# A change to a kernel

A Trainium2 kernel in Tile. Each change is traced through the code before it is run; then its result is given, and at the end why.

## The kernel

This version passes the check below. Parts that the changes do not touch are left out, as marked.

~~~python
from contextlib import ExitStack
import concourse.bass as bass
import concourse.tile as tile
from concourse import mybir
from concourse.masks import make_identity
from concourse._compat import with_exitstack
F32 = mybir.dt.float32
AF = mybir.ActivationFunctionType
ALU = mybir.AluOpType
AX = mybir.AxisListType
PSUM = bass.MemoryType.PSUM
@with_exitstack
# ... lines 13 to 36 left out
):
    nc = tc.nc
    P = 128
    B, T, H = x.shape
    CT = context.shape[1]
    E, C3, RH = e_w1.shape
    KH = H // P
    NT = T // P
    RC = RH // P
    NE = E * RC
    NCH = NE + H // P
    G0 = E * RH
    R0 = G0 + H
    ED = E - 1
    NP = B // 2
    LN_EPS = 1e-5
    SCALE = float(H) ** -0.5
    const = ctx.enter_context(tc.tile_pool(name="const", bufs=1))
    dram = ctx.enter_context(tc.tile_pool(name="dram", bufs=2, space=bass.MemoryType.DRAM))
    setup = ctx.enter_context(tc.tile_pool(name="setup", bufs=2))
    xpool = ctx.enter_context(tc.tile_pool(name="xpool", bufs=2))
    npool = ctx.enter_context(tc.tile_pool(name="npool", bufs=2))
    work = ctx.enter_context(tc.tile_pool(name="work", bufs=2))
    hpool = ctx.enter_context(tc.tile_pool(name="hpool", bufs=1))
    psum = ctx.enter_context(tc.tile_pool(name="psum", bufs=1, space=PSUM))
    spare = []
    bank_of = {}
    def bank(i, name):
        ps = psum.tile([P, 512], F32, tag=f"b{i}", name=name)
        bank_of[ps.name] = i
        return ps
    def spares(*banks):
        spare[:] = banks
    def misc(name):
# ... lines 71 to 78 stand in the diff
    behind_t = const.tile([P, 1], F32, tag="behind_t", name="behind_t")
    def gpsimd_behind(column):
        nc.gpsimd.tensor_copy(behind_t, column)
    def load_table(func):
        nc.scalar.activation(warm_t, warm_t, func)
    x_sb = {}
    TB = 32
    NH = T // 2
    NJ = NH // TB
    SIDES = [(i, h) for i in range(2) for h in range(2)]
    def side(i, h):
        q = (2 * i + h) * TB
        return slice(q, q + TB)
    def tile_rows(rows, a, h):
        lo = h * NH + a * P
        return rows[lo : lo + P, :].rearrange("(j r) d -> r j d", r=TB)
    def load_x(b):
        x_sb[b] = xpool.tile([P, NT, H], F32, tag="x", name=f"x_{b}")
        j, a = b // 2, b % 2
        if j == 0:
            nc.sync.dma_start(x_sb[b], x[b].rearrange("(t p) d -> p t d", p=P))
            return
        for i, h in SIDES:
            nc.sync.dma_start(x_sb[b][side(i, h), :, :], tile_rows(x[2 * j + i], a, h))
    def load_x_blocks(b):
        S["xb", b] = xpool.tile([P, KH, T], F32, tag="xb", name=f"xb_{b}")
        load_blocks([S["xb", b][:, k, :] for k in range(KH)], x[b], 5 if b == B - 2 else 0)
    def rows_of(w):
# ... lines 107 to 126 stand in the diff
    rw, rw2, m0, rw_all, gamma_all = (
        scr[:, NL : NL + 3 * KH * E].rearrange("p (k e) -> p k e", e=E),
        scr[:, NL + P : NL + P + KH * TB].rearrange("p (k e) -> p k e", e=TB),
        scr[:, NL + 2 * P : NL + 2 * P + KH * B],
        scr[:, NL + 4 * P : NL + 4 * P + H * E].rearrange("p (d e) -> p d e", e=E),
        scr[:, NL + 4 * P + H * E : NL + 4 * P + H * E + H],
    )
    nc.vector.memset(eps_t, LN_EPS)
    nc.vector.memset(warm_t, 1.0)
    in_order = ExitStack()
    in_order.enter_context(tc.manual_schedule(engines={mybir.EngineType.Pool}))
    nc.gpsimd.memset(rows, 0.0)
# ... lines 139 to 141 left out
    for src, n in (
# ... lines 143 to 151 left out
    ):
        if src.shape[0] == B or NE < r < NE + 3 * KH:
            late_rows.append((rows[r : r + n, :], src))
# ... lines 155 to 168 left out
    S1, S2, S4 = range(3)
    def load_first(g, part):
        src, n = (e_w1[g], RH) if g < E else (gate_w1, H)
# ... lines 172 to 177 left out
    def load_anchor(g):
        src = e_w1[g] if g < E else gate_w1
        nc.sync.dma_start(wa[g], rows_of(src[anchor, :]))
    def combine(a, sums, add):
        (a11, a12), (a21, a22) = a
        s1, s2, s4 = sums
        add(s1, a21, a22, ALU.add)
        add(s2, s1, a11, ALU.subtract)
        add(a21, a11, a21, ALU.subtract)
        add(s4, a12, s2, ALU.subtract)
# ... lines 188 to 209 left out
    QB = 32
# ... lines 211 to 229 left out
        for _ in range(n):
            nc.tensor.matmul(ps_wake[0][:, :P], zeros, zeros, start=True, stop=True)
    def small_transposes():
        pt = bank(2, "pt_rows")
# ... lines 234 to 240 left out
    def transpose_context(d):
        for k in range(KH):
            pt = bank((2, 6)[k], f"pt_ctx_{d}_{k}")[:, : NX // 2 * P]
# ... lines 244 to 250 left out
    def transpose_weights(dst, w_sb, i, name):
        pt = bank(i, f"pt_{name}")
# ... lines 253 to 272 left out
        ps = bank(1, "ps_kq").rearrange("p (m n) -> p m n", n=H)
# ... lines 274 to 282 left out
        ps = bank(1 - m, f"ps_m_{m}")
# ... lines 284 to 289 left out
    def keep_keys(m):
        first = m0[:, m * B : (m + 1) * B]
# ... lines 292 to 298 left out
    def router_anchor():
        ps = bank(1, "ps_rb")
# ... lines 301 to 309 left out
        dst = rrow.rearrange("e (i j) -> e j i", i=2)
        src = ps[:ED, :B].rearrange("e (j i) -> e j i", i=2)
        nc.scalar.activation(dst, src, AF.Identity, bias=rb_c[:, 0:1])
# ... lines 313 to 345 left out
    def turned(ps, rows_of_k, weights, first):
        for k in range(KH):
            w = weights[:, k, :].rearrange("p (c i f) -> p i c f", i=P // QB, f=QB)
            for i in range(P // QB):
                dst = ps[i * QB : (i + 1) * QB, first : first + weights.shape[2] // (P // QB)]
                nc.tensor.matmul(
                    dst.rearrange("p (c f) -> p c f", f=QB), rows_of_k[:, k, :], w[:, i, :, :],
                    start=(k == 0), stop=(k == KH - 1),
                )
    def anchor_rows(g):
        ps = bank(3, "ps_ar_e")[:, : KH * QB]
        turned(ps, condT, wa[g], 0)
        ar[g] = setup.tile([P, KH * QB], F32, tag="ar", name="ar_e", bufs=1)
        nc.vector.transpose(ar[g], ps)
    def late_anchors():
        ps = bank(7, "ps_ar")
# ... lines 362 to 364 left out
        blocks = work.tile([P, KH, T], F32, tag="xg", name="ar_blocks", bufs=1)[:, 0, :]
        n = E * P + KH * QB
        nc.vector.transpose(blocks[:, :n], ps[:, :n])
        for g in range(E):
            ar[g] = blocks[:, g * P : (g + 1) * P]
        ar["b2"] = blocks[:, E * P : n]
    def anchor_columns(g):
        n = RC if g < E else KH
        cs = slice(g * RC, g * RC + n)
        nc.vector.tensor_tensor(
            abias[:, cs, :],
            ar[g].rearrange("p (c b) -> p c b", b=QB)[:, :, :B],
            b1_c[:, cs].unsqueeze(2).to_broadcast([P, n, B]),
            ALU.add,
# ... lines 379 to 384 stand in the diff
    ow_sb = const.tile([P, KH, H], F32, tag="ow_sb", name="ow_sb")
    gw2_sb = const.tile([P, KH, H], F32, tag="gw2_sb", name="gw2_sb")
    gw2s = const.tile([P, 3, P], F32, tag="gw2s", name="gw2s")
    w2 = {}
    def load_blocks(dst, src, halved=0):
        for k, plane in enumerate(dst):
            for i in range(P // TB):
                lo = k * P + i * TB
                n = NH if k * (P // TB) + i < halved else T
                for t in range(0, T, n):
                    nc.sync.dma_start(
                        plane[i * TB : (i + 1) * TB, t : t + n].rearrange("r (j c) -> r j c", c=TB),
# ... lines 397 to 403 stand in the diff
            block = xpool.tile([P, KH, RH], F32, tag="xb", name=f"w2_{e}")
            w2[e] = [block[:, k, :] for k in range(KH)]
        else:
            w2[e] = [
                work.tile([P, RH], F32, tag=tag, name=f"w2_{e}_{tag}", bufs=1) for tag in ("r11", "r12")
            ]
        load_blocks(w2[e], e_w2[e])
    def transpose_second(u):
        e, i = u // 2, 2 * (u % 2)
        if u == 0:
            w2["T"] = [
                work.tile([P, T], F32, tag="r22", name="w2T_0", bufs=1),
                work.tile([P, 2, NJ, TB], F32, tag="w", name="w2T_1", bufs=1).rearrange(
# ... lines 417 to 419 left out
        for k in range(KH):
            nc.vector.transpose(
                w2["T"][u % 2][:, k * H : (k + 1) * H], w2[e][k][:, i * P : (i + 2) * P]
            )
    def second_layer(u):
        e, i = u // 2, 2 * (u % 2)
        ps = bank((4, 6, 7, 3)[u % 4], f"ps_w2o_{u}")
        for d in range(2):
            for k in range(KH):
                c = k * H + d * P
                nc.tensor.matmul(
                    ps[:, d * H : (d + 1) * H], w2["T"][u % 2][:, c : c + P], ow_sb[:, k, :],
# ... lines 432 to 445 left out
        nc.vector.tensor_copy(b2o, ar["b2"].rearrange("p (i e) -> p i e", e=QB)[:, :, :E])
# ... lines 447 to 451 left out
    S = {}
# ... lines 453 to 484 left out
    def transpose_x(b):
        S["nxT", b] = npool.tile([P, KH, T], F32, tag="nxT", name=f"nxT_{b}")
        for k in range(KH):
            pt = misc(f"pt_x_{b}_{k}")
# ... lines 489 to 523 left out
    def regroup_x(b):
        xg = work.tile([P, KH, T], F32, tag="xg", name=f"xg_{b}", bufs=1)
        load_blocks([xg[:, k, :] for k in range(KH)], S["xd", b // 2][b % 2])
        S["xg", b] = xg
    def transpose_blocks(b):
        xg = S.pop(("xg", b))
        nxT = npool.tile([P, KH, T], F32, tag="nxT", name=f"nxT_{b}")
# ... lines 531 to 534 left out
    def combine_x(j, engine, ts=range(4)):
        b11, b21, b12, b22 = (S["nxT", 2 * j + i][:, k, :] for i in range(2) for k in range(KH))
        if 0 in ts:
            S["T", j] = work.tile([P, 3, T], F32, tag="T", name=f"T_{j}", bufs=1)
        t1, t2, t4 = (S["T", j][:, i, :] for i in range(3))
        t3 = b12
        for i, (dst, p, q) in enumerate(((t1, b12, b11), (t2, b22, t1), (t3, b22, b12), (t4, b21, t2))):
# ... lines 542 to 544 left out
        ps = misc(f"ps_s_{j}")
# ... lines 546 to 556 left out
    def exponents(j):
        ps = S.pop(("ps_s", j))
        w = work.tile([P, 2, NJ, TB], F32, tag="w", name=f"w_{j}", bufs=1)
        S["w", j] = w
        tokens = w.rearrange("p g j c -> p j g c")
# ... lines 562 to 590 left out
    def turn_weights(j):
        wT, w = work.tile([P, T], F32, tag="wT", name=f"wT_{j}", bufs=1), S["w", j]
# ... lines 593 to 636 left out
    def spread_probabilities(j):
# ... lines 638 to 645 left out
        S["pb", j] = work.tile([P, 2, 2, E, NH], F32, tag="pb", name=f"pb_{j}", bufs=1)
# ... lines 647 to 651 left out
    def by_side(flat):
        return flat.rearrange("p (h t) -> p h t", h=2)
    def value_weights(j, g, copy=nc.scalar.copy, whole=True):
# ... lines 655 to 660 left out
        ps = misc(f"ps_vw_{j}_{g}")[:, : n1 - n0]
# ... lines 662 to 676 left out
    JS = NP - 2
    late_v = {}
    def block_rows(n):
# ... lines 680 to 682 left out
        if n is None:
            (a11, a12), (a21, a22) = v
            s1, s2, s4, s3 = free
# ... lines 686 to 694 left out
    def block_columns(part):
        if part not in late_v:
            if part == 0:
                c0, n = 0, RH
                t4 = const.tile([P, RH], F32, tag="late_t4", name="late_t4")
                ts = ow_sb.rearrange("p k n -> p (k n)"), mr[:, :, : B // 2, :], t4
            else:
                c0, n = 2 * RH, RH // 2
                ts = ow_sb[:, 0, :], ow_sb[:, 1, :], mr[:, 0, : B // 2, :].rearrange("p b c -> p (b c)")
# ... lines 704 to 710 left out
    def late_difference(part, n):
        ((b11, b12), (b21, b22)), ts = block_columns(part)
        t1, t2, t4 = (t.rearrange("p k b c -> p k (b c)") if len(t.shape) > 3 else t for t in ts)
        dst, p, m = ((t1, b12, b11), (t2, b22, t1), (b12, b22, b12), (t4, b21, t2))[n]
# ... lines 715 to 717 left out
    def late_product(part, n, ps, start=False):
        ((b11, b12), (b21, b22)), ts = block_columns(part)
        t1, t2, t4 = (t.rearrange("p k b c -> p k (b c)") if len(t.shape) > 3 else t for t in ts)
        rhs = {1: b11, 2: b21, 3: b22, 4: t4, 5: t1, 6: t2, 7: b12}[n]
        product(like(ps, rhs), block_rows(n), rhs, start)
    def late_homes(part):
        (c0, n) = (0, RH) if part == 0 else (2 * RH, RH // 2)
        first, second = S["vw", JS], w1[:, KH, :]
        return [a[:, c0 + i * n : c0 + (i + 1) * n] for a in (first, second) for i in range(2)]
    def late_values(part, banks):
# ... lines 728 to 731 left out
        def first():
# ... lines 733 to 755 left out
    U, Z, Y = {}, {}, {}
    last_half, finished = {}, {}
    def product(ps, lhsT, rhs, start=False):
        return nc.tensor.matmul(ps, lhsT, rhs, start=start, stop=True, skip_group_check=not start)
    def half_product(ps, lhsT, rhs, half, start, ts):
        prior_half, prior = last_half.get(ps.name, (half, None))
        if prior_half == half or start:
            ins = product(ps[:, ts], lhsT, rhs, start)
        else:
# ... lines 765 to 769 left out
            group = f"half_{tag}_{finished[tag][1]}"
# ... lines 771 to 773 left out
            ins = product(ps[:, ts], lhsT, rhs, start)
# ... lines 775 to 778 left out
    def chunk(n, i, d):
        if n == 0:
            return S["hg", i, d]
        c = 2 * GROUPS[n] + d
        return S["h", i, c // RC][:, c % RC, :]
    def silu(j, n, i, d, src=None):
        c = 2 * GROUPS[n] + d
        h = chunk(n, i, d)
        nc.scalar.activation(
            h, h if src is None else src, AF.Silu, bias=abias[:, c, 2 * j + i : 2 * j + i + 1]
        )
    def add(n, i, d, part):
        h = chunk(n, i, d)
# ... lines 792 to 797 stand in the diff
        return nx_operands(j, n, which)[1:]
    def nx_operands(j, n, which):
        q = GROUPS[n]
        c = 2 * q
        A, Bx, T_ = S["nxT", 2 * j], S["nxT", 2 * j + 1], S["T", j]
        def a(k, d):
            return w1[:, k, (c + d) * P : (c + d + 1) * P]
        dst, lhsT, rhs = {
            1: (U, a(0, 0), A[:, 0, :]),
            2: (Y, a(1, 0), A[:, 1, :]),
            3: (Z, ws[:, S4, q, :], Bx[:, 1, :]),
# ... lines 809 to 813 left out
        return dst.get(n), lhsT, rhs
    def nx_product(j, n, which, start=False):
        product(*nx_operands(j, n, which), start=start)
    def weigh_chunk(j, m, i, d):
        q = GROUPS[m]
        if d is None:
            b12 = hidden(j, q, 0, 1)
            nc.vector.tensor_tensor(b12, b12, hidden(j, q, 0, 0), ALU.subtract)
        else:
            h = by_side(hidden(j, q, d, i))
            nc.vector.tensor_tensor(h, h, S["pb", j][:, i, :, 2 * q // RC, :], ALU.mult)
    def gate_layer(j, steps):
# ... lines 826 to 829 left out
        for i in range(2):
            for k in range(KH):
                S["hg", i, k] = hpool.tile([P, T], F32, tag=f"hg{i}{k}", name=f"hg_{2 * j + i}_{k}")
        U[n], Z[n], Y[n] = (bank(i, f"ps_{u}_{j}_{n}") for i, u in ((0, "u"), (2, "z"), (3, "y")))
# ... lines 834 to 849 left out
    SLOTS = (
# ... lines 851 to 892 left out
        "P2.5 P7.6 | k10.5 k11.5 vs",
        "Y.5 P3.6 | a11.6",
        "Y.6 P7.4 | s11.6 w11.6",
        "P7.5 P5.4 | v1 wi",
        "P4.6 V.5 | v2",
        "P5.4 P7.5 | v3",
        "U.6 P3.5 | k11.4 a11.5",
        "P2.6 V.6 | a11.4 s11.5 s11.4 w11.5",
        "P3.5 P2.5 | w11.4",
        "P4.5 V.4 | a10.5",
        "U.5 P2.6 | a00.5 s10.5 s00.5",
        "U.4 P3.4 | w10.5 a00.6",
        "P4.4 P4.5 | w00.5 s00.6",
        "P3.6 P4.6 | df.5 s01.5 w00.6",
        "P3.4 P4.4 | s01.6 a10.6",
    )
    LATE = (
        "s01.4 a10.4",
        "s10.6 s10.4",
        "w01.5 w01.6 w01.4 w10.6 w10.4 df.6 df.4",
    )
    HOME = {
        "U.0": 0, "Z.0": 2, "Y.0": 3, "W.0": 1, "Y.2": 4, "Z.2": 5, "U.1": 6, "Z.1": 7,
        "U.2": 1, "Y.3": 3, "Y.1": 2, "U.3": 0, "Z.3": 4, "U.4": 5, "Y.4": 2, "U.6": 3,
        "Z.6": 6, "U.5": 1, "Z.5": 4, "Z.4": 7, "Y.5": 2, "Y.6": 0,
    }
    ORDER_3 = (
        "P5.1t/0 ms3.2 P1.1b/0 ms3.1 P5.1t/1 ms2.2 Z.0/0 ms3.0 P5.3t/0 ms2.0 Z.0/1 ms2.1 "
        "P1.1t/0 P5.1b/0 P1.1t/1 P5.1b/1 I2.0/0 Z.1/0 I2.0/1 Z.1/1 I3.0/0 P1.1b/1 cA2.0 "
# ... lines 922 to 929 stand in the diff
        "P5.4t/1 V.1/0 K2.2 V.1/1 zs.2 P7.1t/0 E3.1/0 P7.1t/1 vb2.2 E3.1/1 P1.5t/1 V.2/0 "
        "w00.2 P7.2t/0 s10.1 V.2/1 P7.2t/1 P7.1b/1 I2.1/0 w10.1 E3.2 I2.1/1 P7.2b/0 a11.1 "
        "P1.3t/0 s10.2 P7.2b/1 P1.3t/1 df.1 P5.4b/0 cA2.1 K3.1 P4.1b/0 w10.2 I3.2/0 s11.1 "
        "P4.1b/1 J2.1 vb3.1 P5.4b/1 I3.2/1 P1.3b/0 w11.1 U.1/0 k11.4 P1.3b/1 U.1/1 va2.1 "
        "cA3.2 P1.4b/0 P4.1t/0 V10.4 a11.2 P1.4b/1 P4.1t/1 J3.2 xb0 xb1 ys.3 K2.1 s11.2 "
        "P4.2b/0 P1.4t/0 va3.2 P4.2b/1 s01.1 P6.3t/0 vb2.1 E2.3/0 V10.5 K3.2 E2.3/1 U.2/0 "
        "ys.5 P6.3b/0 U.2/1 P6.3b/1 vb3.2 P4.2t/0 E2.5/0 P6.5t/0 w01.1 E2.5/1 P6.5t/1 Z.6/0 "
        "w11.2 P4.2t/1 Z.6/1 Y.5/0 df.2 P6.5b/0 s01.2 Y.5/1 P6.5b/1 P5.6t/0 P1.6b/0 s00.5 "
# ... lines 938 to 946 stand in the diff
        "s01.3 V.4/1 P4.4t/0 w11.4 P4.6b/0 s01.5 P4.4t/1 P4.6b/1 w01.3 "
    )
    LATE_3 = (
        "",
        "s10.4 s01.4 s01.6",
        "w01.5 w10.4 w01.4 w01.6 df.4",
    )
    HOME_3 = {
        "Z.1": 7, "U.1": 4, "Z.3": 5, "I2.0": 6, "I3.0": 1, "U.2": 7, "W.0": 3, "Z.2": 6,
        "I2.2": 1, "I3.1": 3, "Z.5": 0, "Y.1": 2, "U.5": 5, "Y.2": 6, "Z.4": 0, "X.1": 2,
        "X.2": 6, "I2.1": 1, "U.3": 2, "I3.2": 6, "U.4": 3, "Y.3": 0, "Y.5": 4, "Z.6": 1,
        "U.6": 6, "X.5": 7, "Y.4": 4, "Y.6": 0, "X.3": 7, "X.4": 1, "X.6": 0,
    }
    SLOTS_0 = (
        "P1.2 P5.1 |",
        "P1.1 W.0 |",
        "Y.1 Z.1 |",
        "Y.0 Z.0 | w11.0",
        "P2.1 P1.1 | lp0.0 s11.0 a10.0",
        "P5.1 P1.2 | k00.1 a00.0 s10.0",
        "U.0 P5.2 | lp0.1 k00.2 lp0.2",
        "P4.0 P2.1 | lp0.3 k11.1 lp1.0",
        "P6.1 Z.2 | s00.0 a00.1 lp1.1",
        "Y.2 P4.0 | s00.1 lp1.2",
        "P5.2 V.1 | lp1.3 lx s01.0 rl",
        "P2.2 P6.1 | k11.2",
        "P1.6 P3.1 | k10.1",
        "P1.3 P2.2 | rs",
        "P3.1 P3.2 | a00.2 rx",
        "P6.2 P1.3 | a10.1",
        "P2.3 V.2 | st0.0 c2 cg st0.1",
# ... lines 978 to 1032 left out
    def half_layers(j):
        slots, late, home = (SLOTS, LATE, HOME) if j else (SLOTS_0, LATE_0, HOME_0)
        W = {}
        banks_of = {"U": U, "V": Z, "Y": Y, "Z": Z, "W": W}
        def target(kind, n):
            role = kind[0] if kind[0] != "P" else nx_role(kind)
            dst = banks_of[role]
# ... lines 1040 to 1047 left out
        def half(token, k):
            kind, n = token.split(".")
            n = int(n)
            dst, start = target(kind, n)
            rows = row_half(k)
# ... lines 1053 to 1092 left out
        def step(token):
# ... lines 1094 to 1096 left out
            if token in ahead or token[:2] in by_tile:
# ... lines 1098 to 1102 left out
                i, t = int(token[2]), int(token[4])
                by_tile[token[:2]](b0 + i, t, t + 1)
                return
            kind, n = token.split(".")
# ... lines 1107 to 1118 left out
            elif kind == "w11" and not n:
                add(n, 1, 1, W[0])
                read_bank(W[0])
            elif kind[0] == "w":
                weigh_chunk(j, n, i, d)
            elif kind[0] == "a":
                part = {(0, 0): Y, (1, 1): U, (1, 0): Z}[i, d][n]
                add(n, i, d, part)
                read_bank(part)
            elif kind == "s01":
                silu(j, n, 0, 1, U[n])
                read_bank(U[n])
# ... lines 1131 to 1139 stand in the diff
                half(token, k)
            for token in steps.split():
                step(token)
        if not j:
            for u, tokens in enumerate(UNITS_0):
                for token in tokens.split():
                    step(token)
                second_layer(u)
        S["late", j] = [lambda t=tokens: [step(x) for x in t.split()] for tokens in late]
    TOP, BOTTOM = row_half(0), row_half(1)
    LOW, HIGH = slice(0, NH), slice(NH, T)
    def inner_tiles():
        first, second = (xpool.tile([P, NT, H], F32, tag="x", name=f"inner_{i}") for i in range(2))
        first, second = (t.rearrange("p t h -> p (t h)") for t in (first, second))
        S["wi"] = (
            first[:, : 2 * E * P].rearrange("p (s m c) -> p s m c", s=2, c=P),
            ow_sb.rearrange("p k n -> p (k n)")[:, : E * P].rearrange("p (m c) -> p m c", c=P),
        )
        S["in"] = second[:, :T], second[:, T:], first[:, 2 * E * P :]
    def inner_factors(p):
        if p == 2:
            w = w1[:, 1, :G0].rearrange("p (m f c) -> p m f c", f=RC, c=P)
            n1, n2 = w[:, :, 0, :], w[:, :, 2, :]
        else:
            w = ws[:, S4, : NE // 2, :].rearrange("p (m f) c -> p m f c", f=2)
            n1, n2 = w[:, :, 0, :], w[:, :, 1, :]
        return n1[TOP], n1[BOTTOM], n2[TOP], n2[BOTTOM]
    def inner_weights(steps):
        wide, narrow = S["wi"]
        add = nc.vector.tensor_tensor
        for p, step in steps:
            a11, a12, a21, a22 = inner_factors(p)
            s1, s4 = wide[TOP, p - 2], wide[BOTTOM, p - 2]
            s2 = narrow[TOP if p == 2 else BOTTOM]
# ... lines 1174 to 1194 left out
    def inner_x(j, steps):
# ... lines 1196 to 1198 left out
        todo = {
# ... lines 1200 to 1210 left out
            "d8": lambda: sub(c3[TOP], c3[TOP], x3[TOP, HIGH]),
        }
        for step in steps:
            todo[step]()
    def inner_product(j, p, m, n):
        x = S["nxT", 2 * j + p - 2][:, 1, :]
        c1, c2, c3 = S["in"]
        wide, narrow = S["wi"]
        def a(v):
            q = 2 * m + v
            return w1[:, 1, 2 * q * P : (2 * q + 1) * P] if p == 2 else ws[:, S4, q, :]
        s2_rows = TOP if p == 2 else BOTTOM
        return {
            1: lambda: (a(0)[TOP], x[TOP, LOW]),
            2: lambda: (a(0)[BOTTOM], x[BOTTOM, LOW]),
            3: lambda: (wide[BOTTOM, p - 2, m, :], x[BOTTOM, HIGH]),
            4: lambda: (a(1)[BOTTOM], (c1 if p == 2 else c2)[BOTTOM, LOW]),
            5: lambda: (wide[TOP, p - 2, m, :], c1[TOP, LOW] if p == 2 else c2[TOP, HIGH]),
            6: lambda: (narrow[s2_rows, m, :], c1[s2_rows, HIGH]),
            7: lambda: (a(1)[TOP], c2[TOP, LOW] if p == 2 else c3[TOP]),
        }[n]()
    def last_half_layers(j):
        def common(token):
            if token == "r":
                router(j)
                spread_probabilities(j)
            elif token in ("xb0", "xb1"):
                load_x_blocks(2 * j + int(token[2]))
            elif token[0] == "g":
# ... lines 1240 to 1245 stand in the diff
        banks = {"U.0": U[0], "Z.0": Z[0], "Y.0": Y[0]}
        def bank_for(key):
            if key not in banks:
                banks[key] = bank(HOME_3[key], f"ps_{key[0].lower()}_{j}_{key[1:].replace('.', '_')}")
            return banks[key]
        def read(key):
            read_bank(banks[key])
            return banks[key]
        def run_half(key, half, lhsT, rhs, ts):
            start = key not in banks
            half_product(bank_for(key), lhsT, rhs, half, start, ts)
        EVIDENCE = {
            "Y": ("Y", 0), "U": ("U", 0), "Z": ("Z", 1), "V": ("X", 1), "W": ("W", 1),
        }
        def products(kind, n, part):
            ts = (LOW, HIGH)[part]
            if kind in EVIDENCE:
                role, half = EVIDENCE[kind]
# ... lines 1264 to 1266 left out
                rows = (TOP, BOTTOM)[half]
                run_half(
                    f"{role}.{n}", half, S["vw", j][rows, c * P : (c + 1) * P], S["wT", j][rows, ts], ts
                )
            elif kind[0] == "P":
                half = n[-1] == "b"
                n = int(n[:-1])
                rows = (TOP, BOTTOM)[half]
# ... lines 1275 to 1282 left out
            else:
                m, p = int(n), int(kind[1])
                s, half, ts = {
# ... lines 1286 to 1290 left out
        def step(token):
# ... lines 1292 to 1301 left out
            if kind[:2] in ("cA", "ms", "va", "vb"):
                p = int(kind[2])
                key, h = f"I{p}.{n}", quarters(p, n)
                if kind[0] == "c":
                    nc.scalar.copy(h[:, 0::5, :], read(key).rearrange("p (a t) -> p a t", t=NH))
                elif kind[0] == "m":
                    nc.gpsimd.memset(h[:, 4, :], 0.0)
                elif kind[1] == "a":
                    nc.vector.tensor_tensor(h[:, 1, :], read(key)[:, LOW], h[:, 5, :], ALU.add)
                else:
                    u3 = read(key)[:, LOW].unsqueeze(1).to_broadcast([P, 2, NH])
                    nc.vector.tensor_tensor(h[:, 4:6, :], u3, h[:, 4:6, :], ALU.add)
            elif kind in ("ys", "zs"):
                role, i = ("Y", 0) if kind == "ys" else ("X", 1)
                u = read(f"U.{n}")
                nc.vector.tensor_tensor(bank_for(f"{role}.{n}"), u, chunk(n, i, 0), ALU.add)
            elif kind == "V10":
                nc.gpsimd.tensor_tensor(chunk(n, 1, 0), chunk(n, 1, 0), chunk(n, 1, 1), ALU.add)
            elif kind == "k11":
                keep_part(n, 1, 1, read(f"Z.{n}"))
            elif kind == "df":
                weigh_chunk(j, n, None, None)
            elif kind == "w11" and not n:
                add(n, 1, 1, read("W.0"))
            elif kind[0] == "w":
                weigh_chunk(j, n, int(kind[1]), int(kind[2]))
            elif kind[0] == "a":
                role = {"a00": "Y", "a11": "U", "a10": "Z"}[kind]
                add(n, int(kind[1]), int(kind[2]), read(f"{role}.{n}"))
            else:
# ... lines 1332 to 1340 stand in the diff
    gate_sums = {}
    def gate_differences(j, steps=range(4)):
        (b11, b12), (b21, b22) = [[S["hg", i, k] for i in range(2)] for k in range(2)]
        if 0 in steps:
            gate_sums[j] = [
                work.tile([P, T], F32, tag=tag, name=f"g_{name}_{j}", bufs=n)
                for name, tag, n in (("t2", "r21", 1), ("t3", "yb", 2), ("t4", "yb", 2))
            ]
        t2, t3, t4 = gate_sums[j]
        todo = ((b12, b12, b11), (t2, b22, b12), (t3, t2, b11), (t4, b21, t2))
# ... lines 1351 to 1358 stand in the diff
        hg = [[S["hg", i, k] for i in range(2)] for k in range(2)]
# ... lines 1360 to 1365 stand in the diff
                nc.vector.tensor_tensor(hg[k][i], src, part, ALU.add)
                src = hg[k][i]
            nc.scalar.activation(hg[k][i], src, AF.Sigmoid, bias=gb2_c[:, k : k + 1])
        t2, t3, t4 = gate_sums.pop(j)
        g1, g2, g22 = scratch_x("r11"), scratch_x("r12"), scratch_x("r22")
        u, z, y = (bank(i, f"ps_g{n}_{j}") for n, i in (("u", 0), ("z", 2), ("y", 4)))
        product(u, gw[0][0], b11, start=True)
        product(z, gw2s[:, S1, :], b12, start=True)
        finish, finish_silu, weigh_last = S.pop(("late", j))
        finish()
        nc.scalar.copy(g1, u)
        nc.scalar.copy(g22, z)
        run("first")
        spares(6, 7, 4)
        product(y, gw[0][1], b21, start=True)
        product(u, gw2s[:, S2, :], t2)
# ... lines 1382 to 1387 stand in the diff
        run("third")
        run("values")
        product(u, gw[1][0], t3)
        gate(1, 1, g22, u)
        run("begin")
        weigh_last()
        run("gate")
        NQ = NE // 2
        pb = S["pb", j]
        def a(q, i, k):
            return w2o[:, 2 * q + k, i * P : (i + 1) * P]
        def experts(ps, lhs, k, i, start=False):
            for q in range(NQ):
# ... lines 1401 to 1424 stand in the diff
        def store(yb, i, row, ts, queues):
            rows_out = out[2 * j + row, ts, :].rearrange("(j r) c -> r j c", r=TB)
            for m in range(P // TB):
                lo = i * P + m * TB
                queues[m % len(queues)].dma_start(
                    rows_out[:, :, lo : lo + TB],
# ... lines 1431 to 1476 stand in the diff
            finish(r11, y, 0, 0)
            run("P2")
            subtract((0, 1), ((1, 0), (0, 1)))
            experts(u, lambda q: a(q, 1, 0), 0, 0)
            finish(r22, u, 1, 1)
            run("P7")
            experts(z, combo(S4), 1, 1)
            finish(r12, z, 0, 1)
            run("P3")
            experts(u, lambda q: a(q, 1, 1), 0, 1)
# ... lines 1487 to 1524 stand in the diff
            half = slice(d * NX // 2, (d + 1) * NX // 2)
            nc.sync.dma_start(ctx_sb[:, half, :], ctx_rows[:, half, :])
        for w_sb, w in ((wv_sb, Wv), (wk_sb, Wk)):
            nc.scalar.dma_start(w_sb, rows_of(w))
        for dst, src in late_rows:
            nc.scalar.dma_start(dst, src)
        nc.sync.dma_start(wq_sb, rows_of(Wq))
        load_table(AF.Sqrt)
        load_x(0)
# ... lines 1534 to 1550 left out
        statistics(0, 0, NT)
# ... lines 1552 to 1607 left out
        for j in range(NP):
# ... lines 1609 to 1631 left out
            elif j == JS:
                first, second, third, fourth = late_values(1, (6, 5, 7))
# ... lines 1634 to 1694 left out
def kernel(**inputs):
# ... lines 1696 to 1702 left out
    for name in _INS:
        a = _np.ascontiguousarray(inputs[name])
        arrays[f"in_{name}_dram"] = a
        args.append(nc.dram_tensor(f"in_{name}_dram", a.shape, _mybir.dt.from_np(a.dtype), kind="ExternalInput").ap())
    for i, (shape, dtype) in enumerate(_OUTS):
        dt = _mybir.dt.from_np(_np.dtype(dtype))
        args.append(nc.dram_tensor(f"out_{i}_dram", shape, dt, kind="ExternalOutput").ap())
# ... lines 1710 to 1714 left out
~~~

## The check

Each version is built for the chip and then run in the instruction-level simulator with its race detector on. The run must end, and the outputs must be finite and agree with the reference within bounds. A version can fail by a data race, a semaphore race, a deadlock, NaN or inf, wrong values, a read of memory that it has not written, or a refusal by the build. The simulator fills memory that was never written with NaN and refuses most reads of bytes that still belong to an earlier tile. Tile gives a tile its slot at its first write; tiles of one tag take their slots in the order in which the code first writes them, while other ready work may be reordered; a deadlock over slots is found when the kernel is built. The race detector takes semaphore waits and drains, with what follows from them, as order. Queue order serves between TensorE's matmuls and transposes, except in the row-tile case below; on another engine it does not order a compute instruction's write after an earlier compute instruction's read, whatever the distance. It also counts as data races, when nothing orders them, two engines on one PSUM bank and 32-partition quadrant, reads included; two matmuls from different row tiles of one tiling mode into one bank and quadrant; and two Pool instructions in which different Q7 cores both read or both write the same 16 partitions, the cores being counted from each operand's start partition. A wait on an engine's compute instruction covers its earlier compute instructions. Most reads of SBUF or PSUM bytes last written under another tensor's name are refused, padding included.

## Change 1, to the kernel above

~~~diff
--- before.py
+++ after.py
@@ -71,8 +71,8 @@
         spare.append(spare.pop(0))
         return bank(spare[-1], name)
     spares(4, 6, 7, 5)
-    def h_tile(i, g, name):
-        return hpool.tile([P, RC, T], F32, tag=f"h{i}{g}", name=name)
+    def h_tile(i, name):
+        return hpool.tile([P, E, RC, T], F32, tag=f"h{i}", name=name)
     ident = const.tile([P, P], F32, tag="ident", name="ident")
     eps_t = const.tile([P, 1], F32, tag="eps_t", name="eps_t")
     warm_t = const.tile([P, 1], F32, tag="warm_t", name="warm_t")
@@ -107,20 +107,21 @@
         return w.rearrange("(k p) n -> p k n", p=P)
     NX = B * CT // P
     HK = KH * RH
-    def scratch(i, g, name):
-        return h_tile(i, g, name).rearrange("p r t -> p (r t)")
+    scr_tiles = [h_tile(i, f"scr_{i}") for i in range(2)]
+    def scratch(i, g):
+        return scr_tiles[i][:, g].rearrange("p r t -> p (r t)")
     def by_k(flat, n):
         return flat.rearrange("p (k n) -> p k n", n=n)
-    scr = scratch(1, 2, "scr_ctx")
+    scr = scratch(1, 2)
     ctx_sb, ctxT = by_k(scr[:, :HK], H), by_k(scr[:, HK:], B * CT)
-    scr = scratch(1, 1, "scr_w")
+    scr = scratch(1, 1)
     wk_sb, wq_sb, wqT, wv_sb = (by_k(scr[:, i * KH * H : (i + 1) * KH * H], H) for i in range(4))
-    scr = scratch(0, 2, "scr_k")
+    scr = scratch(0, 2)
     wkT, wkqT = (by_k(scr[:, i * KH * H : (i + 1) * KH * H], H) for i in range(2))
     rrow = scr[:ED, HK : HK + B]
-    scr = scratch(0, 0, "scr_wa0")
+    scr = scratch(0, 0)
     wa = {0: by_k(scr[:, :HK], RH), E: by_k(scr[:, HK : HK + KH * H], H)}
-    scr = scratch(1, 0, "scr_small")
+    scr = scratch(1, 0)
     rows = scr[:, P : 2 * P]
     zeros = nc.const_aps.tensor(0.0, [P, P])
     NL = 2 * P + H
@@ -379,6 +380,7 @@
         )
     w2o = const.tile([P, NE, H], F32, tag="w2o", name="w2o")
     w2s = const.tile([P, 3, NE // 2, P], F32, tag="w2s", name="w2s")
+    HC = P // 2
     b2o = const.tile([P, KH, E], F32, tag="b2o", name="b2o")
     b2T = const.tile([P, KH, QB], F32, tag="b2T", name="b2T")
     nc.gpsimd.memset(b2T, 0.0)
@@ -397,7 +399,7 @@
                         src[t : t + n, lo : lo + TB].rearrange("(j r) c -> r j c", r=TB),
                     )
     def late_scratch():
-        scr = scratch(1, 1, "scr_wa")
+        scr = scratch(1, 1)
         wa[1], wa[2] = by_k(scr[:, :HK], RH), by_k(scr[:, HK:], RH)
     def load_second(e):
         if e + 1 < E:
@@ -792,6 +794,11 @@
         nc.vector.tensor_tensor(h, h, part, ALU.add)
     def keep_part(n, i, d, part):
         nc.scalar.copy(chunk(n, i, d), part)
+    def hidden_tiles(j):
+        for i in range(2):
+            S["h", i] = h_tile(i, f"h_{2 * j + i}")
+            for e in range(E):
+                S["h", i, e] = S["h", i][:, e]
     def hidden(j, q, k, i):
         return S["h", i, 2 * q // RC][:, (2 * q + k) % RC, :]
     def nx_factors(j, n, which):
@@ -922,8 +929,8 @@
         "I3.0/1 id5 Z.3/0 r k11.1 Y.0/0 Z.3/1 J2.0 cA3.0 P4.0b/0 id6 P1.2t/0 P4.0b/1 va2.0 "
         "P1.2t/1 J3.0 id7 Y.0/1 id8 P5.3b/0 K2.0 va3.0 P1.2b/0 P4.0t/0 a00.0 P1.2b/1 K3.0 "
         "P5.3b/1 vb2.0 P4.0t/1 s00.0 W.0/0 U.0/0 vb3.0 W.0/1 U.0/1 Z.2/0 P5.3t/1 P5.2b/0 "
-        "w11.0 s01.0 I2.2/0 Z.2/1 I2.2/1 a10.0 k11.3 P5.2b/1 I3.1/0 V10.1 Z.5/0 s11.0 I3.1/1 "
-        "ys.1 Z.5/1 P1.5t/0 s10.0 P5.5b/0 P5.2t/0 E2.1/0 cA2.2 P5.2t/1 g0 E2.1/1 P6.1t/0 "
+        "w11.0 s01.0 I2.2/0 Z.2/1 I2.2/1 a10.0 q2 k11.3 P5.2b/1 I3.1/0 V10.1 Z.5/0 s11.0 I3.1/1 "
+        "ys.1 Z.5/1 P1.5t/0 s10.0 q3 P5.5b/0 P5.2t/0 E2.1/0 cA2.2 P5.2t/1 g0 E2.1/1 P6.1t/0 "
         "cA3.1 P5.5b/1 g1 P6.1t/1 k11.2 P1.5b/0 Y.1/0 g3 P1.5b/1 P5.5t/0 J3.1 ys.2 V10.2 "
         "P5.5t/1 P6.1b/0 Y.1/1 va3.1 P6.1b/1 k11.5 P6.2t/0 E2.2 s00.1 P6.2t/1 g2 Z.4/0 J2.2 "
         "V10.3 Z.4/1 Y.2/0 zs.1 P6.2b/0 Y.2/1 P6.2b/1 va2.2 P5.4t/0 P7.1b/0 s00.2 w00.1 "
@@ -938,9 +945,9 @@
         "w01.2 Y.3/0 P1.6b/1 Y.3/1 zs.5 P5.6b/0 P1.4t/1 P5.6b/1 s00.3 w00.5 P1.6t/0 E3.5/0 "
         "P7.5t/0 ys.4 V.5/0 P7.5t/1 V.5/1 w00.3 P1.6t/1 E3.5/1 Y.4/0 P6.4b/0 ys.6 P5.6t/1 "
         "s10.5 P6.4b/1 P6.3t/1 E2.4 k11.6 Y.6/0 w10.5 P6.6b/0 Y.6/1 P7.5b/0 df.5 P6.4t/0 "
-        "P6.6b/1 P6.4t/1 zs.3 V10.6 E2.6 Y.4/1 P7.5b/1 zs.4 P6.6t/0 s00.6 P7.3b/0 P6.6t/1 "
-        "a11.5 P7.3b/1 s00.4 P7.4t/0 V.3/0 w00.6 P7.4t/1 s11.5 V.3/1 P7.3t/0 w00.4 E3.3/0 "
-        "P7.3t/1 E3.3/1 zs.6 U.5/0 P7.4b/0 U.5/1 s10.3 w11.5 P7.4b/1 P7.6t/0 V.6/0 a11.3 "
+        "P6.6b/1 P6.4t/1 zs.3 V10.6 bs0 E2.6 Y.4/1 P7.5b/1 zs.4 P6.6t/0 s00.6 P7.3b/0 P6.6t/1 "
+        "a11.5 bs1 P7.3b/1 s00.4 P7.4t/0 V.3/0 w00.6 P7.4t/1 s11.5 V.3/1 P7.3t/0 w00.4 E3.3/0 "
+        "P7.3t/1 E3.3/1 zs.6 U.5/0 P7.4b/0 U.5/1 s10.3 bs2 w11.5 P7.4b/1 P7.6t/0 V.6/0 a11.3 "
         "P7.6t/1 V.6/1 P4.5t/0 a11.4 E3.6 s11.3 U.3/0 P7.6b/0 w10.3 U.3/1 P7.6b/1 s10.6 U.4/0 "
         "w11.3 P4.5b/0 U.4/1 s11.4 P4.5b/1 a11.6 P4.3t/0 E3.4 P4.3t/1 w10.6 P4.4b/0 s11.6 "
         "P4.6t/0 P4.4b/1 df.6 P4.6t/1 P4.3b/0 U.6/0 w11.6 P4.3b/1 U.6/1 V.4/0 df.3 P4.5t/1 "
@@ -1131,9 +1138,7 @@
             else:
                 silu(j, n, i, d)
         opened = set()
-        for e in range(E):
-            for i in range(2):
-                S["h", i, e] = h_tile(i, e, f"h_{2 * j + i}_{e}")
+        hidden_tiles(j)
         for slot in slots:
             products, steps = slot.split("|")
             for k, token in enumerate(products.split()):
@@ -1240,6 +1245,10 @@
                 gate_differences(j, (int(token[1]),))
             elif token[:2] in ("ix", "id"):
                 inner_x(j, (token[1:],))
+            elif token[0] == "q":
+                combine_sub(int(token[1]))
+            elif token[:2] == "bs":
+                bias_sums.append(bias_begin(j, *BIAS[int(token[2])]))
             else:
                 return False
             return True
@@ -1332,9 +1341,7 @@
                 i, d = int(kind[1]), int(kind[2])
                 src = {"s01": "U"}.get(kind) if not n else {"s00": "Y", "s10": "X", "s01": "U"}.get(kind)
                 silu(j, n, i, d, None if src is None else read(f"{src}.{n}"))
-        for e in range(E):
-            for i in range(2):
-                S["h", i, e] = h_tile(i, e, f"h_{2 * j + i}_{e}")
+        hidden_tiles(j)
         for token in ORDER_3.split():
             step(token)
         S["late", j] = [lambda t=tokens: [step(x) for x in t.split()] for tokens in LATE_3]
@@ -1351,8 +1358,120 @@
         for n in steps:
             dst, p, m = todo[n]
             nc.vector.tensor_tensor(dst, p, m, ALU.subtract)
+    SPLIT = (2, 3)
+    def sub_rows(p):
+        return (1, 0) if p == 3 else (0, 1)
+    def sub_weights(p):
+        w = w2o[:, 1::2, :P] if p == 2 else w2s[:, S4]
+        w = w.rearrange("p (e v) c -> p v e c", v=2)
+        return [[w[:, v, :, i * HC : (i + 1) * HC] for v in range(2)] for i in sub_rows(p)]
+    def sub_sums(p):
+        if not sub_sum_tiles:
+            many = work.tile([P, KH, T], F32, tag="xg", name="sub_w", bufs=1).rearrange("p k t -> p (k t)")
+            one = work.tile([P, 2, NJ, TB], F32, tag="w", name="sub_w4", bufs=1).rearrange("p h j r -> p (h j r)")
+            size = E * HC
+            flat = [many[:, n * size : (n + 1) * size] for n in range(5)] + [one[:, :size]]
+            sub_sum_tiles[:] = [f.rearrange("p (e c) -> p e c", c=HC) for f in flat]
+        at = 3 * SPLIT.index(p)
+        return sub_sum_tiles[at : at + 3]
+    sub_sum_tiles = []
+    def combine_sub(p):
+        combine(sub_weights(p), sub_sums(p), nc.gpsimd.tensor_tensor)
+    def sub_parts():
+        by_e = lambda flat: flat[:, : E * NH].rearrange("p (e t) -> p e t", t=NH)
+        size = E * NH
+        tile_ = work.tile([P, 3, T], F32, tag="T", name="sub_T", bufs=1).rearrange("p n t -> p (n t)")
+        parts = {2: [by_e(tile_[:, n * size :]) for n in range(2)], 3: []}
+        for n in range(2):
+            tile_ = xpool.tile([P, NT, H], F32, tag="x", name=f"sub_{n}")
+            parts[3].append(by_e(tile_.rearrange("p t h -> p (t h)")))
+        return parts
+    def more_parts(parts):
+        by_e = lambda flat: flat[:, : E * NH].rearrange("p (e t) -> p e t", t=NH)
+        held = work.tile([P, 4 * E * NH], F32, tag="pb", name="sub_pb", bufs=1)
+        for n, p in enumerate((2, 2, 3, 3)):
+            parts[p].append(by_e(held[:, n * E * NH :]))
+    def bias_begin(j, i, row, tag=None):
+        role = f"r{i + 1}{row + 1}"
+        r = work.tile([P, T], F32, tag=tag or role, name=f"{role}_{j}", bufs=1)
+        nc.scalar.activation(
+            by_side(r), S["pb", j][:, row, :, 1, :], AF.Identity, bias=b2o[:, i, 0:1],
+            scale=b2o[:, i, 1:2],
+        )
+        return r
+    def bias_rest(j, r, i, row):
+        for e in range(2, E):
+            nc.vector.scalar_tensor_tensor(
+                by_side(r), S["pb", j][:, row, :, e, :], b2o[:, i, e : e + 1], by_side(r), ALU.mult, ALU.add
+            )
+    BIAS = ((0, 0), (1, 1), (0, 1), (1, 0))
+    bias_sums = []
     def outputs(j, steps):
         last = j == NP - 1
+        if last:
+            bias_sums.append(bias_begin(j, *BIAS[3], "wT"))
+            for r, (i, row) in zip(bias_sums, BIAS):
+                bias_rest(j, r, i, row)
+            parts = sub_parts()
+            late_tiles = [npool.tile([P, KH, T], F32, tag="nxT", name=f"late_{n}") for n in range(2)]
+            blocks = {}
+            for p in SPLIT:
+                blocks[p] = [
+                    [S["h", p - 2][:, :, 2 * v + 1, t * NH : (t + 1) * NH] for t in range(2)]
+                    for v in range(2)
+                ]
+        def sub_step(p, n):
+            (b11, b12), (b21, b22) = blocks[p]
+            if n == 2 and len(parts[p]) == 2:
+                more_parts(parts)
+            dst = parts[p][n]
+            a, b = ((b12, b11), (b22, parts[p][0]), (b22, b12), (b21, parts[p][1]))[n]
+            nc.vector.tensor_tensor(dst, a, b, ALU.subtract)
+        def sub_operands(p, n):
+            (a11, a12), (a21, a22) = sub_weights(p)
+            s1, s2, s4 = sub_sums(p)
+            (b11, _), (b21, b22) = blocks[p]
+            t1, t2, t3, t4 = parts[p]
+            return {
+                1: (a11, b11), 2: (a12, b21), 3: (s4, b22), 4: (a22, t4),
+                5: (s1, t1), 6: (s2, t2), 7: (a21, t3),
+            }[n]
+        def split_products(results):
+            chain, banks = (
+                {p: bank(b, f"ps_{name}{p}") for p, b in zip(SPLIT, bs)}
+                for name, bs in (("chain", (0, 2)), ("split", (5, 4)))
+            )
+            rest = {p: late_tiles[0][:, n, :] for n, p in enumerate(SPLIT)}
+            near, far = ({p: (TOP, BOTTOM)[sub_rows(p)[n]] for p in SPLIT} for n in range(2))
+            def home(p, n):
+                if n in (1, 6, 7):
+                    return chain[p][far[p], LOW]
+                return banks[p][far[p] if n == 4 else near[p], HIGH if n in (3, 5) else LOW]
+            def both(n):
+                todo = [(home(p, n), *sub_operands(p, n)) for p in SPLIT]
+                for e in range(E):
+                    for ps, lhs, rhs in todo:
+                        product(ps, lhs[:, e, :], rhs[:, e, :], start=n in (1, 2, 4, 5) and e == 0)
+            def read(n, dst, rows, ts):
+                for p in SPLIT:
+                    src, to = home(p, n), dst[p][rows[p], ts]
+                    if ts == slice(0, T):
+                        src, to = src.unsqueeze(1).to_broadcast([HC, 2, NH]), by_side(to)
+                    nc.scalar.copy(to, src)
+            both(1)
+            read(1, rest, near, LOW)
+            both(2)
+            both(6)
+            read(6, rest, near, HIGH)
+            both(5)
+            read(5, banks, far, HIGH)
+            both(7)
+            read(7, rest, far, slice(0, T))
+            both(3)
+            for p in SPLIT:
+                keep(results[p], rest[p])
+            both(4)
+            return banks
         def run(point):
             for step in steps.get(point, ()):
                 step()
@@ -1360,6 +1479,9 @@
         (b11, b12), (b21, b22) = hg
         gw = [[gw2_sb[:, k, i * P : (i + 1) * P] for k in range(2)] for i in range(2)]
         def scratch_x(tag):
+            if last:
+                n, k = {"r11": (1, 0), "r12": (0, 1), "r22": (0, 0)}[tag]
+                return late_tiles[n][:, k, :]
             return work.tile([P, T], F32, tag=tag, name=f"g_{tag}_{j}", bufs=1)
         def gate(k, i, src, part=None):
             if part is not None:
@@ -1382,6 +1504,8 @@
         nc.scalar.copy(g2, u)
         finish_silu()
         gate(0, 0, g1, y)
+        if last:
+            sub_step(3, 0)
         run("second")
         product(z, gw2s[:, S4, :], b22)
         gate(0, 1, g2, z)
@@ -1401,24 +1525,17 @@
                 product(ps, lhs(q), hidden(j, q, k, i), start=start and q == 0)
         def combo(s):
             return lambda q: w2s[:, s, q, :]
-        def subtract(dst, other):
+        def subtract(dst, other, es=range(E)):
             (k, i), (k2, i2), (k3, i3) = dst, *other
-            for e in range(E):
+            for e in es:
                 d, p, m = (
                     S["h", ii, e].rearrange("p (q k) t -> p q k t", k=2)[:, :, kk, :]
                     for kk, ii in ((k, i), (k2, i2), (k3, i3))
                 )
                 nc.vector.tensor_tensor(d, p, m, ALU.subtract)
-        def bias_sum(role, i, row):
-            r = work.tile([P, T], F32, tag=role, name=f"{role}_{j}", bufs=1)
-            nc.scalar.activation(
-                by_side(r), pb[:, row, :, 1, :], AF.Identity, bias=b2o[:, i, 0:1],
-                scale=b2o[:, i, 1:2],
-            )
-            for e in range(2, E):
-                nc.vector.scalar_tensor_tensor(
-                    by_side(r), pb[:, row, :, e, :], b2o[:, i, e : e + 1], by_side(r), ALU.mult, ALU.add
-                )
+        def bias_sum(i, row):
+            r = bias_begin(j, i, row)
+            bias_rest(j, r, i, row)
             return r
         def keep(r, ps):
             nc.vector.tensor_tensor(r, r, ps, ALU.add)
@@ -1431,46 +1548,52 @@
                     yb[m * TB : (m + 1) * TB, ts].rearrange("r (j c) -> r j c", c=TB),
                 )
         def finish(r, ps, i, row):
+            nc.vector.tensor_tensor(r, r, ps, ALU.add)
+            finish_sum(r, i, row)
+        def finish_sum(r, i, row):
             yb = work.tile([P, T], F32, tag="yb", name=f"yb_{2 * j + row}_{i}")
-            nc.vector.tensor_tensor(r, r, ps, ALU.add)
             nc.vector.tensor_tensor(r, r, S["hg", row, i], ALU.mult)
             nc.vector.transpose(yb, r)
-            nc.gpsimd.tensor_tensor(yb, yb, S["xb", 2 * j + row][:, i, :], ALU.add)
+            if last:
+                nc.gpsimd.dma_start(yb, S["xb", 2 * j + row][:, i, :], accum_op=ALU.add)
+            else:
+                nc.gpsimd.tensor_tensor(yb, yb, S["xb", 2 * j + row][:, i, :], ALU.add)
             store(yb, i, row, slice(0, T), (nc.sync,))
-        def finish_early(r, i, row):
-            xb = S["xb", 2 * j + row][:, i, :]
-            yb = work.tile([P, T], F32, tag="yb", name=f"yb_{2 * j + row}_{i}")
-            nc.vector.transpose(yb, xb)
-            nc.vector.tensor_tensor(r, r, S["hg", row, i], ALU.mult)
-            nc.vector.tensor_tensor(r, r, yb, ALU.add)
-        def gated(ps, i, row, ts):
-            g = S["hg", row, i][:, ts]
-            nc.vector.tensor_tensor(g, ps, g, ALU.mult)
-            return g
-        def finish_late(r, ps, i, row):
-            g = gated(ps, i, row, slice(0, T))
-            nc.vector.tensor_tensor(r, r, g, ALU.add)
-            nc.vector.transpose(g, r)
-            store(g, i, row, slice(0, T), (nc.scalar, nc.sync))
-        r11, r22, r12, r21 = (
-            bias_sum(f"r{i + 1}{row + 1}", i, row) for i, row in ((0, 0), (1, 1), (0, 1), (1, 0))
-        )
+        def turned_x(i, row):
+            yb = late_tiles[1][:, row, :]
+            nc.vector.transpose(yb, S["xb", 2 * j + row][:, i, :])
+            return yb
+        r11, r22, r12, r21 = bias_sums if last else (bias_sum(i, row) for i, row in BIAS)
         ug = u
         u, y, z = (bank(i, f"ps_{n}2_{j}") for i, n in ((1, "u"), (3, "y"), (5, "z")))
         experts(u, lambda q: a(q, 0, 0), 0, 0, start=True)
         product(ug, gw[1][1], t4)
         gate(1, 0, ug)
+        if last:
+            sub_step(3, 1)
+            for n in range(2):
+                sub_step(2, n)
         keep(r11, u)
+        if last:
+            xbT = [turned_x(1, 0)]
         run("P1")
         experts(z, combo(S1), 0, 1, start=True)
-        subtract((0, 1), ((1, 1), (0, 1)))
+        for e in range(E):
+            subtract((0, 1), ((1, 1), (0, 1)), (e,))
+            if last:
+                subtract((0, 0), ((0, 1), (0, 0)), (e,))
         keep(r22, z)
         run("P8")
-        subtract((0, 0), ((0, 1), (0, 0)))
+        if not last:
+            subtract((0, 0), ((0, 1), (0, 0)))
         run("P5")
         experts(u, combo(S2), 0, 1)
+        if last:
+            keep(r12, z)
+            xbT.append(turned_x(1, 1))
         keep(r12, u)
-        gpsimd_behind(r12[:, 0:1])
+        if not last:
+            gpsimd_behind(r12[:, 0:1])
         run("P6")
         if j + 1 < NP:
             experts(y, lambda q: a(q, 0, 1), 1, 0, start=True)
@@ -1487,38 +1610,52 @@
             finish(r21, u, 1, 0)
             run("P4")
             return
-        def turn_rest(r):
-            rest = work.tile([P, 2, NT, P], F32, tag="xg", name="rest", bufs=1)
-            for n, part in enumerate((S["hg", 0, 0], r)):
-                pt = misc(f"pt_rest_{n}")
-                for t in range(NT):
-                    ts = slice(t * P, (t + 1) * P)
-                    nc.tensor.transpose(pt[:, ts], part[:, ts], ident)
-                nc.scalar.copy(rest[:, n, :, :].rearrange("p t c -> p (t c)"), pt)
-            return rest
+        def turn_rest(rest, n, part):
+            pt = misc(f"pt_rest_{n}")
+            for t in range(NT):
+                ts = slice(t * P, (t + 1) * P)
+                nc.tensor.transpose(pt[:, ts], part[:, ts], ident)
+            nc.scalar.copy(rest[:, n, :, :].rearrange("p t c -> p (t c)"), pt)
         def token_experts(ps, t):
             for q in range(NQ):
-                product(ps, hidden(j, q, 1, 0)[:, t * P : (t + 1) * P], a(q, 0, 1), start=q == 0)
-        def finish_rows(y, rest, ps, t, queue):
+                product(ps, hidden(j, q, 0, 1)[:, t * P : (t + 1) * P], a(q, 1, 1), start=q == 0)
+        def finish_rows(y, rest, ps, t):
             nc.vector.tensor_tensor(y, ps, rest[:, 0, t, :], ALU.mult)
             nc.vector.tensor_tensor(y, y, rest[:, 1, t, :], ALU.add)
-            queue.dma_start(out[2 * j, t * P : (t + 1) * P, :P], y)
+        for n in (2, 3):
+            for p in SPLIT:
+                sub_step(p, n)
         subtract((0, 1), ((1, 0), (0, 1)))
-        experts(z, combo(S4), 1, 1)
-        finish_early(r11, 0, 0)
-        finish_early(r21, 1, 0)
-        finish(r12, z, 0, 1)
+        results = {2: r11, 3: r12}
+        ends = split_products(results)
+        for row, p in enumerate(SPLIT):
+            finish(results[p], ends[p], 0, row)
+        nc.vector.tensor_tensor(r22, r22, S["hg", 1, 1], ALU.mult)
+        nc.vector.tensor_tensor(r22, r22, xbT[1], ALU.add)
         experts(u, lambda q: a(q, 1, 0), 0, 0)
-        finish(r22, u, 1, 1)
-        rest = turn_rest(r11)
-        experts(u, lambda q: a(q, 1, 1), 0, 1)
-        tokens = [bank(b, f"ps_tokens_{b}")[:, :P] for b in (2, 0, 5, 3)]
+        tokens = [bank(b, f"ps_tokens_{b}")[:, :P] for b in (3, 0, 2, 5)]
+        rest = late_tiles[0].rearrange("p k (t c) -> p k t c", c=P)
+        y = late_tiles[1][:, 0, :].rearrange("p (t c) -> p t c", c=P)
+        token_experts(tokens[0], 0)
+        turn_rest(rest, 0, S["hg", 0, 1])
+        keep(r21, u)
+        nc.vector.tensor_tensor(r21, r21, S["hg", 0, 1], ALU.mult)
+        nc.vector.tensor_tensor(r21, r21, xbT[0], ALU.add)
+        g = S["hg", 1, 1]
+        nc.vector.tensor_tensor(g, u, g, ALU.mult)
+        nc.vector.tensor_tensor(r22, r22, g, ALU.add)
+        token_experts(tokens[1], 1)
+        turn_rest(rest, 1, r21)
+        nc.vector.transpose(g, r22)
+        store(g, 1, 1, slice(0, T), (nc.sync,))
         for t in range(NT):
-            token_experts(tokens[t], t)
-        finish_late(r21, u, 1, 0)
-        y = work.tile([P, NT, P], F32, tag="yb", name="y_rows")
-        for t in range(NT):
-            finish_rows(y[:, t, :], rest, tokens[t], t, nc.sync if t % 2 else nc.scalar)
+            if t > 1:
+                token_experts(tokens[t], t)
+            finish_rows(y[:, t, :], rest, tokens[t], t)
+            if t:
+                first = t - 1 if t == 1 else t
+                rows = out[2 * j, first * P : (t + 1) * P, P:].rearrange("(t p) c -> p t c", p=P)
+                (nc.gpsimd if t < 3 else nc.scalar).dma_start(rows, y[:, first : t + 1, :])
     with tc.manual_schedule(engines=None):
         ctx_rows = context.flatten_outer_dims().rearrange("(t p) d -> p t d", p=P)
         for d in range(2):
~~~

### Trace

**1. The diff, hunk by hunk.**
- `h_tile`: six tiles, tags `h{i}{g}` of [P,RC,T], become two, tags `h0`/`h1`, [P,E,RC,T].
- Scratch: `scr_tiles` (`scr_0`, `scr_1`) replace five separately named tiles; `late_scratch` reuses `scr_1`.
- `HC` = 64; `hidden_tiles(j)` sets `S["h", i]` and its per-`e` views.
- `ORDER_3` gains `q2 q3 bs0 bs1 bs2`; `common` dispatches them.
- New helpers: `combine_sub` (Pool; tags `xg`, `w`), `sub_parts` (`T`, `x`), `more_parts` (`pb`), `bias_begin`/`bias_rest`.
- `outputs`, last pair: `late_tiles` (tag `nxT`), `sub_step`, `split_products` (banks 0, 2, 5, 4), an accumulating DMA in `finish_sum`, a changed tail in which tokens use banks 3, 0, 2, 5.

**2. Sizes.** `HK = KH * RH`, and a scratch holds two of them; with T=512, H=256, E=3 and RH=512, RC=4 and NE=12. An `h{i}` tile is 3·4·512·4 = 24 KiB, equal to three old 8 KiB tags. `many` needs 5·192=960 of 1024 columns; `one` 192 of 512. `sub_T` holds 2·768=1536 of 1536; each `x` tile 768 of 1024; `sub_pb` 4·768=3072, equal to `pb` (2·2·3·256). No tag grows.

**3. Merged scratch: can a scratch access come after the first `h_0`/`h_1` write?** The new tile is released only once every scratch region is finished. Printed users (`ctx_sb`, `wk_sb`, `wa`, `rw`, `m0`) are setup code. `SLOTS_0` begins writing hidden chunks near `k00.1` and continues with `rl`, `rs`, `rx`, `c2`, `cg`; their bodies are left out. Printed second-layer weights come from `xb`, `r11`, `r12`, not scratch. No printed line shows a late scratch access; this stays an unseen residue.

**4. `q2`, `q3`: who still needs the weights changed in place?** `combine` does `add(a21, a11, a21, ALU.subtract)`. For p=2 the weights are `w2o[:, 1::2, :P]`, that is a(q,0,1); a21 is v=0, columns 64..127. In earlier pairs `experts(y, lambda q: a(q, 0, 1), 1, 0, ...)` reads them, under `j + 1 < NP`. `S.pop(("late", j))` in `outputs` puts each pair's outputs after its half layers, so those reads are traced earlier than `q2` on that structure; the pair loop is left out. The last pair uses a(q,0,1) only through the split, and the tail now uses a(q,1,1). For p=3, S4 of `w2s` is likewise used only through the split. Tags `xg` and `w`: their earlier holders are last read by `transpose_blocks` and `turn_weights`, which precede `q2`. Pool operands are SBUF and all start at partition 0, so each core keeps its own partitions.

**5. Bias tokens.** `bs0..2` write `r11`, `r22`, `r12`; BIAS order is (0,0),(1,1),(0,1),(1,0), matching `r11, r22, r12, r21 = bias_sums`. The fourth cannot take `r21`, where gate difference t2 lives, and goes to `wT`. Every E/V/W product precedes `outputs`, and `LATE_3` has none, so `wT` is free. The gate scratch that used r11/r12/r22 moves to `late_tiles`: g1 at late_1[0], g2 at late_0[1], g22 at late_0[0]. These are disjoint.

**6. `sub_step` timing.** `sub_step(3, 0)` runs before `weigh_last()`. It reads `S["h", 1][:, :, 2v+1, ...]`, i=1, k=1, needing w11.1 to w11.6. `ORDER_3` holds w11.1, .2, .3, .4, .5, .6; `LATE_3` holds only w01, w10 and df. Closed. For p=2, w01.4/.5/.6 are in `weigh_last`; `sub_step(2, n)` follows it. Does `more_parts` overwrite `pb` too soon? It is first written at n=2, after `bias_rest` and all weighing. The blocks are never destinations: k=1 is read by `subtract`, which writes k=0.

**7. Outer algebra.** `df` leaves h01=t1. Per e: h01=b22−t1=t2, then h00=t2−b11. But t3 is b22−b12, and t2−h00 would be b22−b12+b11−b11, which is t3; `experts` P1 and P5 read their operands in earlier lines. Closed. r11=P1+split P2; r12 gets z (P5), u (P1+P6), split P3; r22 gets z, then u after P7; r21 gets u and the tokens carry t4·a(q,1,1). h01 becomes t4 after P6. All consistent.

**8. Inner algebra, homes run by hand.** p=2: near=TOP, far=BOTTOM; p=3 the reverse.
- Step 1 to chain far LOW; copied to `rest` near LOW.
- Step 2 to banks near LOW, start.
- Step 6 accumulates on the chain; P1+P6 copied to near HIGH.
- Step 5 to banks near HIGH, start: bits of near LOW clear, but P2 is complete and its data stays, as the Trainium skill's PSUM page states (bits are cleared, not data).
- `read(5, banks, far, HIGH)` puts P5 at far HIGH.
- Step 7 makes P1+P6+P7, broadcast to both far halves.
- Step 3 adds to near HIGH, whose bits were set by step 5.
- Step 4 starts at far LOW; far HIGH keeps ScalarE's data.

Results: near LOW P1+P2; near HIGH P1+P6+P5+P3; far LOW P1+P6+P7+P4; far HIGH P1+P6+P7+P5. Correct with t4=b21−t2. Every quarter is written before `finish` reads the whole bank.

**9. Bank conflicts.** All these matmuls contract over 128 partitions, so no two row tiles meet; 64-column outputs start at 0 or 64. ScalarE reads of chain far overlap step 2 in other banks; step 6 to the same chain tile is a tracked dependence, as are step 3 after `read(5)` and step 4 after its write. Bank 5's z is last read by `keep(r12, z)`, bank 0's by `gate(1, 0, ug)`, both earlier. ScalarE crossing 64 partitions keeps 64-row operands. `y` in bank 3 is unwritten in the last pair, so it takes no slot.

**10. Tail and DMA.** `rest` in late_0 is overwritten by `turn_rest` after `keep(results[p], rest[p])`. `y` in late_1[0] overwrites xbT[0], whose reader `r21 + xbT[0]` is traced before the first `finish_rows`. `g` is multiplied into r22 first, then replaced by u·g, then by the transpose: (r22+u)·g+x. Row stores cover t=0..1, 2, 3 of columns P:. Accumulating DMA sits on GpSimd, which the Trainium skill's DMA page requires; it is fp32 both sides, follows the transpose and precedes the store through the same `yb`. Those are tile dependences.

**11. Tag order.** `sub_0` then `sub_1` are written by steps (3,0), (3,1), after the inner products. `yb` slots held by gate t3 and t4 are released by products before `finish`. No cycle shows.

**12. Forecast.** No fault was found in printed lines. The riskiest access is the ScalarE value at banks far HIGH across step 4's start, closed by `start=n in (1, 2, 4, 5) and e == 0` clearing bits only. The remaining doubt is a scratch use in the left-out `SLOTS_0` handlers, which would deadlock. A pass is expected.

Verdict before the run: it passes the check (chance of passing: 75 in 100).

### Result

The version passed the check. It also gave the right result on a Trainium2 chip.

## Why change 1 passed

A near version deadlocked:

~~~text
DeadlockException: Deadlock detected!
Tile r21_3_3064 (needed by I-3065, InstActivation from kernel.py::1392) is waiting for a slot of tag 'r21' of pool 'work' (bufs=1); all of that tag's slots are held by g_t2_3_2754.
Tile ps_gz_3_3110 (needed by I-3113, InstMatmult from kernel.py::761) is waiting for a slot of tag 'b2' of pool 'psum' (bufs=1); all of that tag's slots are held by ps_u_3__3_2838.
If the tiles on a line above must be live at the same time, raise bufs= for their tag or give some of them another tag.
  line 1826, in kernel: with _tile.TileContext(nc) as tc:
~~~

From that version to this one (the hunks that bear on the fault; 8 others are left out):

~~~diff
--- before.py
+++ after.py
@@ -950,5 +950,5 @@
         "P7.3t/1 E3.3/1 zs.6 U.5/0 P7.4b/0 U.5/1 s10.3 bs2 w11.5 P7.4b/1 P7.6t/0 V.6/0 a11.3 "
         "P7.6t/1 V.6/1 P4.5t/0 a11.4 E3.6 s11.3 U.3/0 P7.6b/0 w10.3 U.3/1 P7.6b/1 s10.6 U.4/0 "
-        "w11.3 P4.5b/0 U.4/1 s11.4 bs3 P4.5b/1 a11.6 P4.3t/0 E3.4 P4.3t/1 w10.6 P4.4b/0 s11.6 "
+        "w11.3 P4.5b/0 U.4/1 s11.4 P4.5b/1 a11.6 P4.3t/0 E3.4 P4.3t/1 w10.6 P4.4b/0 s11.6 "
         "P4.6t/0 P4.4b/1 df.6 P4.6t/1 P4.3b/0 U.6/0 w11.6 P4.3b/1 U.6/1 V.4/0 df.3 P4.5t/1 "
         "s01.3 V.4/1 P4.4t/0 w11.4 P4.6b/0 s01.5 P4.4t/1 P4.6b/1 w01.3 "
@@ -1379,15 +1379,20 @@
         combine(sub_weights(p), sub_sums(p), nc.gpsimd.tensor_tensor)
     def sub_parts():
-        by_e = lambda flat: flat.rearrange("p (e t) -> p e t", t=NH)
+        by_e = lambda flat: flat[:, : E * NH].rearrange("p (e t) -> p e t", t=NH)
+        size = E * NH
         tile_ = work.tile([P, 3, T], F32, tag="T", name="sub_T", bufs=1).rearrange("p n t -> p (n t)")
-        size = E * NH
-        parts = {2: [by_e(tile_[:, n * size : (n + 1) * size]) for n in range(2)], 3: []}
+        parts = {2: [by_e(tile_[:, n * size :]) for n in range(2)], 3: []}
         for n in range(2):
-            tile_ = xpool.tile([P, NT, H], F32, tag="x", name=f"sub_{n}").rearrange("p t h -> p (t h)")
-            parts[3].append(by_e(tile_[:, :size]))
+            tile_ = xpool.tile([P, NT, H], F32, tag="x", name=f"sub_{n}")
+            parts[3].append(by_e(tile_.rearrange("p t h -> p (t h)")))
         return parts
-    def bias_begin(j, i, row):
+    def more_parts(parts):
+        by_e = lambda flat: flat[:, : E * NH].rearrange("p (e t) -> p e t", t=NH)
+        held = work.tile([P, 4 * E * NH], F32, tag="pb", name="sub_pb", bufs=1)
+        for n, p in enumerate((2, 2, 3, 3)):
+            parts[p].append(by_e(held[:, n * E * NH :]))
+    def bias_begin(j, i, row, tag=None):
         role = f"r{i + 1}{row + 1}"
-        r = work.tile([P, T], F32, tag=role, name=f"{role}_{j}", bufs=1)
+        r = work.tile([P, T], F32, tag=tag or role, name=f"{role}_{j}", bufs=1)
         nc.scalar.activation(
             by_side(r), S["pb", j][:, row, :, 1, :], AF.Identity, bias=b2o[:, i, 0:1],
@@ -1405,4 +1410,5 @@
         last = j == NP - 1
         if last:
+            bias_sums.append(bias_begin(j, *BIAS[3], "wT"))
             for r, (i, row) in zip(bias_sums, BIAS):
                 bias_rest(j, r, i, row)
~~~

The easiest place to break is the fourth bias sum, whose usual tag `r21` has one slot. In the last pair that slot holds gate difference t2: `("t2", "r21", 1)`, written at `g1` (`g0` writes only b12), read at `g2` and `g3`, and last read in `outputs` by `product(u, gw2s[:, S2, :], t2)`.

The near version had `bs3` in `ORDER_3`, so the `r21` activation was issued there. Its message gives both ends of the cycle. `r21_3` waits for `g_t2_3`. `ps_gz_3` waits for bank 2, held by `ps_u_3__3` (`"U.3": 2`). The code supplies the likely rest: `s01.3`, which reads U.3 on ScalarE, stands after `bs3`. The gate's `product(z, ...)` therefore never gets bank 2, and the t2 product behind it on TensorE never frees `r21`.

This version drops `bs3` and issues `bias_sums.append(bias_begin(j, *BIAS[3], "wT"))` at the start of `outputs`, after `s01.3`. The printed `wT` readers are the products whose kinds stand in `EVIDENCE` (Y, U, Z, V and W), all in `ORDER_3` and none in `LATE_3`, so that slot frees without anything issued later.

The rule comes from the message: a one-slot tag must be released by work that does not wait for the new writer. Moving the token without changing the tag was not run.

The trace in hindsight. The forecast was right. Step 5 decided it: it saw that the fourth sum cannot take `r21`, "where gate difference t2 lives", and that `wT` is free. It did not follow the bank 2 half of the cycle. It also names the wrong `wT` readers: `EVIDENCE` has no E and does have Y, U and Z, whose products also all precede `outputs`, so its conclusion holds.

Step 6 is false at "`LATE_3` holds only w01, w10 and df": `LATE_3` also holds `s10.4`, `s01.4` and `s01.6`. It holds no w11, so the conclusion stands. `sub_step(3, 0)` itself reads only the v = 0 blocks.

Step 7's "t2−h00 would be b22−b12+b11−b11" is right only with h00 read before the write, while it still holds b11: the code then forms h00 = t2−b11, which is b22−b12, so h00 becomes t3.

Step 2 rests on shape values not printed. Steps 3 and 4 rest partly on left-out handlers and the pair loop. The pass settles the doubt kept in steps 3 and 12: no late scratch use deadlocks here.

To carry over. When an instruction on an in-order engine is moved ahead and writes a one-slot tag, find the last reader of that slot's holder. Check that this reader, and the PSUM bank its engine must get first, need nothing queued behind the moved instruction.
